# A change to a kernel

A Trainium2 kernel in raw Bass. Each change is traced through the code before it is run; then its result is given, and at the end why.

## The inputs

From the reference program:

~~~python
kernel_name = 'mk_adj_preln_d1_adj_256_a331c0'
_drawn_inputs = setup_inputs
def setup_inputs(seed: int = 0):
    np.random.seed(seed)
    _w = jnp.asarray
    def _rec_inputs():
        import jax
        import jax.numpy as jnp
        _gk = jax.random.key(seed)
        x = -0.0005146 + 1 * jax.random.normal(jax.random.fold_in(_gk, 1), (8, 2048, 256), jnp.float32)
        _w = (1.0 + jnp.arange(2048, dtype=jnp.float32)) ** -0.5
        _w = _w / _w.mean()
        _pij = jnp.clip(0.00195312 * _w[:, None] * _w[None, :], 0.0, 1.0)
        _a = jax.random.uniform(jax.random.fold_in(_gk, 2), (8, 2048, 2048)) < _pij
        adj = _a.astype(jnp.int32)
        return x, adj
    x, adj = _rec_inputs()
    def _L0_gnn_setup():
        import jax, jax.numpy as jnp
        import numpy as np
        B, N, C, OUT, S = (4, 2048, 256, 256, 25)
        DENSITY = 0.008
        key = jax.random.key(seed)
        kA, kX, kW = jax.random.split(key, 3)
        A = jax.random.bernoulli(kA, DENSITY, (B, N, N)).astype(jnp.int32)
        X = jax.random.normal(kX, (B, N, C), dtype=jnp.float32)
        W = jax.random.normal(kW, (2 * C, OUT), dtype=jnp.float32) * np.float32(1.0 / np.sqrt(2 * C))
        b = jnp.zeros((OUT,), dtype=jnp.float32)
        return {'A': A, 'X': X, 'W': W, 'b': b}
    _L0_gnn_all = _L0_gnn_setup()
    _L0_gnn_in = {k: v for k, v in _L0_gnn_all.items() if k in ('W', 'b', )}
    del _L0_gnn_all
    return {
        "x": x,
        "adj": adj,
        "L0_gnn_W": _L0_gnn_in["W"],
        "L0_gnn_b": _L0_gnn_in["b"],
    }
def setup_inputs(seed=0):
    import zlib
    import numpy as np
    out = dict(_drawn_inputs(seed))
    spreads = {'L0_gnn_b': (0.0, 0.1)}
    factors = {}
    for name, (base, spread) in spreads.items():
        noise = np.random.default_rng([zlib.crc32(name.encode()), seed]).standard_normal(out[name].shape)
        drawn = base * np.exp(spread * noise) if base else spread * noise
        out[name] = jnp.asarray(drawn.astype(out[name].dtype))
    for name, factor in factors.items():
        out[name] = (out[name] * factor).astype(out[name].dtype)
    return out
~~~

## The kernel

This version passes the check below. Parts that the changes do not touch are left out, as marked.

~~~python
from contextlib import ExitStack
import concourse.bass as bass
from concourse import mybir
ALU = mybir.AluOpType
ACT = mybir.ActivationFunctionType
F32 = mybir.dt.float32
BF16 = mybir.dt.bfloat16
I32 = mybir.dt.int32
U32 = mybir.dt.uint32
I16 = mybir.dt.int16
U16 = mybir.dt.uint16
I8 = mybir.dt.int8
# ... lines 13 to 18 left out
QT = 4
RING_A, RING_B = 8, 2
SINGLE = 8
RING_ADJ, RING_AGG = 3, 3
# ... lines 23 to 25 left out
def value(batch, per_batch, more):
    return batch * per_batch + more
def due(level):
    return not isinstance(level, int) or level > 0
# ... lines 30 to 40 left out
def build(nc, x, adj, w, b, out):
    B, N, C = x.shape
    OUT = w.shape[1]
    NT = N // P
    NQ = NT // QT
# ... lines 46 to 63 left out
    with ExitStack() as ctx:
# ... lines 65 to 71 left out
        before = sb("before", [P, P], BF16)
# ... lines 73 to 89 left out
        adj_in = sb("adj_in", [P, RING_ADJ, N], I32)
# ... lines 91 to 147 left out
        x_landed = [sem(f"x_landed{i}") for i in range(NQ)]
        adj_landed = [sem(f"adj_landed{i}") for i in range(RING_ADJ)]
# ... lines 150 to 172 left out
        gathered_first = sem("gathered_first")
        gathered = [sem(f"gathered{i}") for i in range(RING_A)]
        slot_maxed = sem("slot_maxed")
        group_step = sem("group_step")
        rest_maxed = sem("rest_maxed")
        scattered = [sem(f"scattered{i}") for i in range(NQ)]
        agg_landed = [sem(f"agg_landed{i}") for i in range(NQ)]
        h_ready = sem("h_ready")
        turned = sem("turned")
        joined = sem("joined")
        y_ready = sem("y_ready")
        y_copied = sem("y_copied")
        y_added = sem("y_added")
        out_stored = [sem(f"out_stored{i}") for i in range(NQ)]
        passed_pool, passed_dve, passed_act, passed_pe = [sem(f"passed_{e}") for e in ("pool", "dve", "act", "pe")]
        block = ctx.enter_context(nc.Block())
        @block.sync
        def _(sp):
            sp.dma_start(w_sb[:, :, :], w.rearrange("(k p) n -> p k n", p=P)).then_inc(const_landed, 16)
            sp.dma_start(b_sb[:, :], b.rearrange("(a n) -> a n", a=1)).then_inc(const_landed, 16)
            def load_x(nb, par, q):
                if due(level := value(nb, 16, -16)):
                    sp.wait_ge(out_stored[q], level)
                sp.dma_start(xs[:, par, q * QT:(q + 1) * QT, :],
                             x_rows[nb, :, q * QT:(q + 1) * QT, :]).then_inc(x_landed[q], 16)
            def load_adj(nb, t0, t1):
                for t in range(t0, t1):
                    if due(level := value(nb, NT, user_before(t, RING_ADJ, NT) + 1)):
# ... lines 201 to 224 stand in the diff
            iteration(B - 3, 1)
            iteration(B - 2, 0, with_next=False)
            sp.wait_ge(bits_stored, B * 16)
            for s in out_stored:
                sp.wait_ge(s, B * 16)
            for s in h_stored:
                sp.wait_ge(s, B * 16 * NQ)
            for s in scattered:
                sp.wait_ge(s, B * 16 * QT)
        @block.gpsimd
        def _(pool):
            g = nc.gpsimd
            g.iota(iota_i[:, :], pattern=[[1, P]], base=0, channel_multiplier=0).then_inc(const_pool, 1)
            g.iota(position[:, :], pattern=[[1, N]], base=0, channel_multiplier=0).then_inc(const_pool, 1)
            g.iota(row_in_tile[:, :], pattern=[[0, 1]], base=0, channel_multiplier=1,
                   allow_small_or_imprecise_dtypes=True).then_inc(const_pool, 1)
            g.memset(ident[:, :], 0.0).then_inc(const_pool, 1)
            g.memset(before[:, :], 0.0).then_inc(const_pool, 1)
            pool.wait_ge(const_pool, 5)
            g.affine_select(out=ident[:, :], in_=ident[:, :], compare_op=ALU.not_equal, fill=1.0, base=0,
                            pattern=[[-1, P]], channel_multiplier=1).then_inc(const_pool, 1)
            g.affine_select(out=before[:, :], in_=before[:, :], compare_op=ALU.is_ge, fill=1.0, base=0,
                            pattern=[[-1, P]], channel_multiplier=1).then_inc(const_pool, 1)
            def gather(dst, par, column, s):
                pool.indirect_dma_start(dst, None, h_dram[par], bass.IndirectOffsetOnAxis(ap=column, axis=0),
                                        bounds_check=N - 1, oob_is_err=False).then_inc(s, 16)
            def past_two(n, one):
                one(2)
# ... lines 253 to 280 left out
            def scatter(b_, par):
                pool.wait_ge(slot_maxed, value(b_, NSLOT, NSLOT))
                pool.sem_inc(passed_pool, 1)
                pool.wait_ge(turned, value(b_, NT, CREDIT - NT))
# ... lines 285 to 290 left out
            def first_slot(i, par):
                n = pool.value_load(n_tiles[0:1, par, S - 1:S], min_val=0, max_val=NT)
                def one(t):
                    if t % QT == 0:
                        pool.wait_ge(agg_zeroed, value(i, NQ, t // QT + 1))
# ... lines 296 to 313 left out
                        one(1)
                    with pool.If(n > 2):
                        if k > RING_B:
                            pool.wait_ge(slot_maxed, value(i, NSLOT, k - RING_B))
                            pool.sem_inc(passed_pool, 1)
                        past_two(n, one)
                    pool.sem_inc(passed_pool, 1)
            def four_slots(i, par, g):
                k0 = SINGLE + 1 + 4 * g
                n = pool.value_load(n_tiles[0:1, par, S - 1 - k0:S - k0], min_val=0, max_val=NT)
                def four(t):
                    for k in range(k0, k0 + 4):
                        gather(buf_a[:, (k - 1) % RING_A, t, :], par, idx[:, par, k, t:t + 1],
                               gathered[(k - 1) % RING_A])
                with pool.If(n > 0):
                    pool.wait_ge(slot_maxed, value(i, NSLOT, k0 + 3 - RING_A))
                    pool.sem_inc(passed_pool, 1)
                    four(0)
                    with pool.If(n > 1):
                        four(1)
                    with pool.If(n > 2):
                        for k in range(k0, k0 + 4):
                            if k - RING_B < k0:
                                pool.wait_ge(slot_maxed, value(i, NSLOT, min(k - RING_B, k0 - 1)))
                            else:
                                pool.wait_ge(rest_maxed, pool.snap(rest_done, min_val=0, max_val=60000) + (k - RING_B - k0 + 1))
                            pool.sem_inc(passed_pool, 1)
                            past_two(n, lambda t: gather(buf_b[:, k % RING_B, t - 2, :], par, idx[:, par, k, t:t + 1],
# ... lines 342 to 348 stand in the diff
                    pool.wait_ge(s, value(i, 16 * NQ, 16 * NQ))
                    pool.sem_inc(passed_pool, 1)
                first_slot(i, par)
                pool.wait_ge(bufs_zeroed, value(i, 1, 1))
                pool.sem_inc(passed_pool, 1)
                for k in range(1, SINGLE + 1):
# ... lines 355 to 362 stand in the diff
            rest_done = pool.alloc_register("rest_done")
            pool.reg_mov(rest_done, 0)
            heavy(0, 0)
            iteration(0, 0)
            with pool.Fori(0, B // 2 - 1) as pair:
                iteration(pair * 2 + 1, 1)
                iteration(pair * 2 + 2, 0)
            iteration(B - 1, 1, with_next=False)
        @block.scalar
        def _(act):
            a = nc.scalar
            act.wait_ge(const_dve, 10)
            act.wait_ge(const_landed, 32)
            def zero_bufs(i):
                if due(level := value(i, NSLOT, 0)):
                    act.wait_ge(slot_maxed, level)
                    act.sem_inc(passed_act, 1)
                zb = zeros[:, :].unsqueeze(1)
                a.activation(buf_a[:, :, :, :].rearrange("p r t c -> p (r t) c"),
                             zb.to_broadcast([P, RING_A * 2, C]), ACT.Copy)
                a.activation(buf_b[:, :, :, :].rearrange("p r t c -> p (r t) c"),
                             zb.to_broadcast([P, RING_B * (NT - 2), C]), ACT.Copy).then_inc(bufs_zeroed, 1)
            def zero_agg(i):
                for q in range(NQ):
                    if due(level := value(i, 16 * QT, 0)):
                        act.wait_ge(scattered[q], level)
                    a.activation(agg[:, q * QT:(q + 1) * QT, :],
                                 zeros[:, :].unsqueeze(1).to_broadcast([P, QT, C]),
                                 ACT.Copy).then_inc(agg_zeroed, 1)
            def sign_tile(nb, t):
                if t % QT == 0:
                    if due(level := value(nb, NQ, t // QT - 1)):
                        act.wait_ge(signs_used, level)
                        act.sem_inc(passed_act, 1)
                act.wait_ge(adj_landed[t % RING_ADJ],
                            value(nb, 16 * len(range(t % RING_ADJ, NT, RING_ADJ)), 16 * (t // RING_ADJ) + 16))
                a.activation(
                    signs[:, t // QT % 2, t % QT, :].rearrange("p (w j e) -> p w e j", j=8, e=4),
                    adj_in[:, t % RING_ADJ, :].rearrange("p (w e j) -> p w e j", e=4, j=8),
                    ACT.Sign).then_inc(signed, 1)
            def store_bits(nb):
                act.wait_ge(bits_packed, value(nb, NQ, NQ))
                act.sem_inc(passed_act, 1)
                if due(level := value(nb, 1, 0)):
                    act.wait_ge(idx_ready, level)
                    act.sem_inc(passed_act, 1)
                act.dma_start(bits_rows, bits[:, :, :]).then_inc(bits_stored, 16)
            def norm(nb, par, half):
                t0, t1 = half * NT // 2, (half + 1) * NT // 2
                act.wait_ge(stats_ready, value(nb, 2, half + 1))
                a.activation(std[:, t0:t1], mean_var[:, t0:t1, 1], ACT.Sqrt, bias=eps[:, :]).then_inc(std_ready, 1)
                if due(level := value(nb, NSLOT, -NSLOT)):
                    act.wait_ge(slot_maxed, level)
                    act.sem_inc(passed_act, 1)
                act.wait_ge(norm_ready, value(nb, 2, half + 1))
                act.sem_inc(passed_act, 1)
                for pair_t in range(t0 // 2, t1 // 2):
                    if due(level := value(nb, 16 * NQ, 16 * (pair_t // 2))):
                        act.wait_ge(h_stored[pair_t % 2], level)
                        act.sem_inc(passed_act, 1)
                    for t in range(2 * pair_t, 2 * pair_t + 2):
                        a.activation(h_out[:, pair_t % 2, t % 2, :], xs[:, par, t, :], ACT.Relu,
                                     bias=shift[:, par, t:t + 1], scale=rstd[:, par, t:t + 1]).then_inc(h_written, 1)
                    act.wait_ge(h_written, value(nb, NT, 2 * pair_t + 2))
                    act.sem_inc(passed_act, 1)
                    act.dma_start(h_rows[par][:, 2 * pair_t:2 * pair_t + 2, :],
                                  h_out[:, pair_t % 2, :, :]).then_inc(h_stored[pair_t % 2], 16)
            def load_agg(b_, par, q):
                if q == 0:
                    for s in scattered:
                        act.wait_ge(s, value(b_, 16 * QT, 16 * QT))
                        act.sem_inc(passed_act, 1)
                act.wait_ge(y_added, value(b_, NQ, user_before(q, RING_AGG, NQ) + 1 + CREDIT))
                act.sem_inc(passed_act, 1)
                act.dma_start(agg_in[:, q % RING_AGG, :, :], agg_rows[par][:, q * QT:(q + 1) * QT, :]).then_inc(agg_landed[q], 16)
            def h_again(b_, par, t):
                act.wait_ge(turned, value(b_, NT, t - 1 + CREDIT))
                a.activation(h_tile[:, t % 2, :], xs[:, par, t, :], ACT.Relu, bias=shift[:, par, t:t + 1],
                             scale=rstd[:, par, t:t + 1]).then_inc(h_ready, 1)
            def join(b_, t):
                act.wait_ge(y_ready, value(b_, NT, t - 1 + CREDIT))
                act.wait_ge(turned, value(b_, NT, t + 1 + CREDIT))
                act.sem_inc(passed_act, 1)
                a.activation(joined_t[:, t % 2, :], turned_ps[t % 2][:, :], ACT.Copy).then_inc(joined, 1)
            def relu_y(b_, t):
                act.wait_ge(y_ready, value(b_, NT, t + 1 + CREDIT))
                a.activation(agg_in[:, t // QT % RING_AGG, t % QT, :], y_ps[t % 2][:, :], ACT.Relu).then_inc(y_copied, 1)
            def store_out(b_, par, q):
                act.wait_ge(y_added, value(b_, NQ, q + 1 + CREDIT))
# ... lines 452 to 458 stand in the diff
                for t in range(q * QT, (q + 1) * QT):
# ... lines 460 to 467 stand in the diff
            def iteration(i, par, with_a=True, with_next=True, with_b=True, with_c=True):
                other = 1 - par
                with_next = with_a and with_next
                if with_b:
                    zero_bufs(i)
                    zero_agg(i)
# ... lines 474 to 502 stand in the diff
            with act.Fori(0, B // 2 - 2) as pair:
                iteration(pair * 2 + 1, 1)
                iteration(pair * 2 + 2, 0)
            iteration(B - 3, 1)
            iteration(B - 2, 0, with_next=False)
            iteration(B - 1, 1, with_a=False)
            iteration(B, 0, with_a=False, with_b=False)
        @block.tensor
        def _(pe):
            pe.wait_ge(const_pool, 7)
            pe.wait_ge(const_dve, 10)
            pe.wait_ge(const_landed, 32)
            def turn(b_, t):
                pe.wait_ge(joined, value(b_, NT, t - 1 + CREDIT))
                pe.wait_ge(h_ready, value(b_, NT, t + 1))
                pe.sem_inc(passed_pe, 1)
                if t % QT == 0:
                    pe.wait_ge(agg_landed[t // QT], value(b_, 16, 16))
                    pe.sem_inc(passed_pe, 1)
                for c in range(KC):
                    src = h_tile[:, t % 2, c * P:(c + 1) * P] if c < 2 else agg_in[:, t // QT % RING_AGG, t % QT, (c - 2) * P:(c - 1) * P]
                    last = nc.tensor.transpose(turned_ps[t % 2][:, c * P:(c + 1) * P], src, ident[:, :])
                last.then_inc(turned, 1)
            def multiply(b_, t):
                pe.wait_ge(y_copied, value(b_, NT, t - 1 + CREDIT))
                pe.wait_ge(joined, value(b_, NT, t + 1 + CREDIT))
                pe.sem_inc(passed_pe, 1)
                nc.tensor.matmul(y_ps[t % 2][:, :], ones_f[0:1, 0:P], b_sb[:, :], start=True, stop=False)
                for c in range(KC):
# ... lines 532 to 549 stand in the diff
                        last = nc.tensor.matmul(
                            ranked_ps[:, d * COLS:(d + 1) * COLS], select[:, s % 2, d * P:(d + 1) * P],
                            carried[:, s, :], start=(s == 0 and d == 0), stop=(s == NT - 1), skip_group_check=True)
# ... lines 553 to 567 stand in the diff
            total_first = dve.alloc_register("total_first")
            totals = [dve.alloc_register(f"total{i}") for i in range(RING_A)]
            rest_done = dve.alloc_register("rest_done")
            heavy_total = dve.alloc_register("heavy_total")
            heavy_done = dve.alloc_register("heavy_done")
            for r in (total_first, *totals, rest_done, heavy_total, heavy_done):
                dve.reg_mov(r, 0)
            def read(r):
                return dve.snap(r, min_val=0, max_val=60000)
            v.memset(zeros[:, :], 0.0)
            v.memset(ones_f[:, :], 1.0)
            v.memset(ones_bf[:, :], 1.0)
            v.memset(eps[:, :], EPS)
            for i in range(GROUP):
                v.memset(bit_of[:, i:i + 1], 1 << i)
                v.memset(pick[:, i:i + 1], (1 << (7 + i)) | 127)
                v.memset(bit_late[:, i:i + 1], float(GROUP - i))
            for t in range(NT):
                ins = v.memset(tile_no[:, t:t + 1], float(t))
            ins.then_inc(const_dve, 1)
            dve.wait_ge(const_pool, 7)
            v.tensor_copy(group_no[:, :], iota_i[:, :]).then_inc(const_dve, 1)
            dve.wait_ge(const_dve, 2)
            v.tensor_scalar(group_late[:, :], group_no[:, :], -65536.0, 65536.0 * (NG - 1), ALU.mult,
                            ALU.add).then_inc(const_dve, 1)
            v.tensor_scalar(counts_down[:, :], group_no[:, 0:NV], -1.0, float(S), ALU.mult,
                            ALU.add).then_inc(const_dve, 1)
            for t in range(NT):
# ... lines 596 to 600 left out
            def pack_quad(nb, q):
                def step(n):
                    return value(nb, PACK * NQ, PACK * q + n)
# ... lines 604 to 606 left out
                if due(level := value(nb, NQ, q)):
                    dve.wait_ge(found_ready, level)
# ... lines 609 to 619 left out
                if q == 0:
                    if due(level := value(nb, 16, 0)):
                        dve.wait_ge(bits_stored, level)
# ... lines 623 to 637 left out
                    ins = v.max(top_groups[:, t, :], keys[:, t, :])
                ins.then_inc(pack_step, 1)
                dve.wait_ge(pack_step, step(6))
                v.tensor_tensor(cand[:, :, :, :].rearrange("p t g i -> p (t g) i"),
                                top_groups[:, :, :].rearrange("p t g -> p (t g)").unsqueeze(2).to_broadcast([P, QT * 8, GROUP]),
                                pick[:, :].unsqueeze(1).to_broadcast([P, QT * 8, GROUP]),
                                ALU.bitwise_and).then_inc(pack_step, 1)
                dve.wait_ge(pack_step, step(7))
                dve.sem_inc(passed_dve, 1)
                for t in range(QT):
                    ins = v.max(found[:, q * QT + t, :], cand[:, t, :, :].rearrange("p g i -> p (g i)"))
                ins.then_inc(found_ready, 1)
            NORM = 6
            def norm_stats(nb, par, half):
                t0, t1 = half * NT // 2, (half + 1) * NT // 2
                for q in range(2 * half, 2 * half + 2):
                    dve.wait_ge(x_landed[q], value(nb, 16, 16))
                    dve.sem_inc(passed_dve, 1)
                for t in range(t0, t1):
                    ins = v.bn_stats(stats[:, t, :], xs[:, par, t, :])
                ins.then_inc(norm_step, 1)
                if due(level := value(nb, 2, half - 1)):
                    dve.wait_ge(std_ready, level)
                    dve.sem_inc(passed_dve, 1)
                dve.wait_ge(norm_step, value(nb, NORM, 3 * half + 1))
                dve.sem_inc(passed_dve, 1)
                for t in range(t0, t1):
                    ins = v.bn_aggr(mean_var[:, t, :], stats[:, t, :])
# ... lines 666 to 672 stand in the diff
                v.reciprocal(rstd[:, par, t0:t1], std[:, t0:t1]).then_inc(norm_step, 1)
                dve.wait_ge(norm_step, value(nb, NORM, 3 * half + 2))
                v.scalar_tensor_tensor(shift[:, par, t0:t1], mean_var[:, t0:t1, 0], -1.0, rstd[:, par, t0:t1], ALU.mult,
                                       ALU.mult).then_inc(norm_step, 1)
                dve.wait_ge(norm_step, value(nb, NORM, 3 * half + 3))
                dve.sem_inc(norm_ready, 1)
            RANK = 34
            def count_rows(nb, steps):
                f2 = found[:, :, :].rearrange("p t k -> p (t k)")
                dve.wait_ge(found_ready, value(nb, NQ, NQ))
                dve.sem_inc(passed_dve, 1)
                v.tensor_copy(found_f[:, :], f2).then_inc(found_step, steps.up())
                dve.wait_ge(found_step, steps.now)
                dve.sem_inc(passed_dve, 1)
                v.tensor_scalar(found_f[:, :].bitcast(I32), found_f[:, :].bitcast(I32), 23, None,
                                     ALU.logical_shift_right).then_inc(found_step, steps.up())
                v.tensor_scalar(f2, f2, 127, None, ALU.bitwise_and).then_inc(found_step, steps.up())
                dve.wait_ge(found_step, steps.now)
                dve.sem_inc(passed_dve, 1)
                if due(level := value(nb, NT, 0)):
                    dve.wait_ge(carried_step, level)
                v.tensor_copy(carried[:, :, 0:LIGHT], found[:, :, :]).then_inc(found_step, steps.up())
                v.tensor_scalar(carried[:, :, LIGHT:2 * LIGHT],
                                     found_f[:, :].bitcast(I32).rearrange("p (t k) -> p t k", k=8),
                                     -133.0, 0.0, ALU.add, ALU.max).then_inc(found_step, steps.up())
                half = bits[:, :, :].rearrange("p t w -> p (t w)").bitcast(U16)
                pa, pb = pop_a, pop_b
                v.tensor_scalar(pa, half, 1, 0x5555, ALU.logical_shift_right, ALU.bitwise_and).then_inc(found_step, steps.up())
# ... lines 701 to 737 left out
                if due(level := value(nb, 1, 0)):
                    dve.wait_ge(hist_ready, level)
# ... lines 740 to 742 left out
            def rank_rows(nb, steps):
                dve.wait_ge(hist_ready, value(nb, 1, 1))
                v.tensor_tensor_scan(cum[:, :], ones_f[:, :], total_ps[:, :], 0.0, ALU.mult, ALU.add).then_inc(found_step, steps.up())
                dve.wait_ge(found_step, steps.now)
                dve.sem_inc(passed_dve, 1)
                v.tensor_tensor(spot[:, :], cum[:, :], total_ps[:, :], ALU.subtract).then_inc(found_step, steps.up())
                dve.wait_ge(found_step, steps.now)
                dve.sem_inc(passed_dve, 1)
                v.tensor_tensor(spot[:, :], spot[:, :], before_ps[:, :], ALU.add).then_inc(found_step, steps.up())
                dve.wait_ge(found_step, steps.now)
                dve.sem_inc(passed_dve, 1)
                v.tensor_tensor(spot[:, :], spot[:, :], onehot[:, :, :].rearrange("p v t -> p (v t)"), ALU.mult).then_inc(found_step, steps.up())
                dve.wait_ge(found_step, steps.now)
                dve.sem_inc(passed_dve, 1)
                v.tensor_reduce(rank[:, :], spot[:, :].rearrange("p (v t) -> p t v", v=NV), AX_X, ALU.add).then_inc(found_step, steps.up())
                dve.wait_ge(found_step, steps.now)
                dve.sem_inc(passed_dve, 1)
            def select_rows(nb, s0, s1):
                for s in range(s0, s1):
                    if due(level := value(nb, NT, s - 1)):
                        dve.wait_ge(carried_step, level)
                    v.tensor_scalar(select[:, s % 2, :], position[:, :], rank[:, s:s + 1], None,
                                    ALU.is_equal).then_inc(select_ready, 1)
            def index_rows(nb, par, steps):
                for s in scattered:
                    if due(level := value(nb, 16 * QT, -16 * QT)):
                        dve.wait_ge(s, level)
# ... lines 770 to 875 left out
            def heavy_rows(i, par):
                n = dve.value_load(n_tiles[0:1, par, S:S + 1], min_val=0, max_val=NT // 2)
                dve.reg_add(heavy_total, heavy_total, n * 32)
                with dve.If(n > 0):
                    dve.wait_ge(heavy_landed, read(heavy_total))
                    dve.sem_inc(passed_dve, 1)
                    with dve.Fori(0, n) as d:
# ... lines 883 to 889 left out
            def slot(i, par, k):
                n = dve.value_load(n_tiles[0:1, par, S - 1 - k:S - k], min_val=0, max_val=NT)
                if k == 1:
                    n0 = dve.value_load(n_tiles[0:1, par, S - 1:S], min_val=0, max_val=NT)
                    dve.reg_add(total_first, total_first, n0 * 16)
                    dve.wait_ge(agg_zeroed, value(i, NQ, NQ))
                    dve.sem_inc(passed_dve, 1)
                    dve.wait_ge(bufs_zeroed, value(i, 1, 1))
                    dve.sem_inc(passed_dve, 1)
                    with dve.If(n0 > 0):
                        dve.wait_ge(gathered_first, read(total_first))
                        dve.sem_inc(passed_dve, 1)
                total = totals[(k - 1) % RING_A]
                dve.reg_add(total, total, n * 16)
                if due(level := value(i, NSLOT, k - 1)):
                    dve.wait_ge(slot_maxed, level)
                    dve.sem_inc(passed_dve, 1)
                with dve.If(n > 0):
                    dve.wait_ge(gathered[(k - 1) % RING_A], read(total))
                    dve.sem_inc(passed_dve, 1)
                    with dve.If(n > 1):
                        with dve.If(n > 2):
                            with dve.If(n > 4):
                                with dve.If(n > 8):
                                    maxed(8, NT, k)
                                maxed(4, 8, k)
                            maxed(2, 4, k)
                        maxed(1, 2, k)
                    dve.sem_inc(passed_dve, 1)
                maxed(0, 1, k).then_inc(slot_maxed, 1)
# ... lines 920 to 932 left out
                            with dve.If(n > 4):
                                with dve.If(n > 8):
                                    maxed(8, NT, k0 + j)
                                maxed(4, 8, k0 + j)
                            maxed(2, 4, k0 + j).then_inc(rest_maxed, 1)
                            dve.reg_add(rest_done, rest_done, 1)
                            dve.wait_ge(rest_maxed, read(rest_done))
                            dve.sem_inc(passed_dve, 1)
                    for j in range(4):
                        dve.wait_ge(gathered[r + j], read(totals[r + j]))
                        dve.sem_inc(passed_dve, 1)
                def fold(t):
                    return v.tensor_tensor(buf_a[:, r:r + 2, t, :], buf_a[:, r:r + 2, t, :], buf_a[:, r + 2:r + 4, t, :],
                                           ALU.max)
                with dve.If(n > 1):
                    fold(1)
                fold(0).then_inc(group_step, 1)
                dve.wait_ge(group_step, value(i, 2 * NGRP, 2 * g4 + 1))
                dve.sem_inc(passed_dve, 1)
                with dve.If(n > 1):
                    maxed(1, 2, k0)
                maxed(0, 1, k0).then_inc(group_step, 1)
                dve.wait_ge(group_step, value(i, 2 * NGRP, 2 * g4 + 2))
                dve.sem_inc(passed_dve, 1)
                with dve.If(n > 1):
                    maxed(1, 2, k0 + 1)
                maxed(0, 1, k0 + 1).then_inc(slot_maxed, 4)
            def add_x(b_, par, q):
# ... lines 961 to 1009 stand in the diff
                if with_a:
                    norm_stats(nb, other, 1)
                if with_b:
                    four_slots(i, par, 1)
                if with_a:
                    norm_scale(nb, other, 1)
                if with_b:
                    four_slots(i, par, 2)
# ... lines 1018 to 1028 stand in the diff
def kernel(**inputs):
    import numpy as _np
    import concourse.bacc as _bacc
    from concourse import mybir as _mybir
    from concourse.bass_utils import run_bass_kernel_spmd as _run
    nc = _bacc.Bacc("TRN2", target_bir_lowering=False, num_devices=1)
    arrays, args = {}, []
    for name in _INS:
        a = _np.ascontiguousarray(inputs[name])
        arrays[f"in_{name}_dram"] = a
        args.append(nc.dram_tensor(f"in_{name}_dram", a.shape, _mybir.dt.from_np(a.dtype), kind="ExternalInput").ap())
    shape = tuple(inputs["x"].shape)
    args.append(nc.dram_tensor("out_dram", shape, _mybir.dt.float32, kind="ExternalOutput").ap())
    build(nc, *args)
    r = _run(nc, [arrays], core_ids=[0])
    return r.results[0]["out_dram"]
~~~

## The check

Each version is built for the chip and then run in the instruction-level simulator with its race detector on. The run must end, and the outputs must be finite and agree with the reference within bounds. A version can fail by a data race, a semaphore race, a deadlock, NaN or inf, wrong values, a read of memory that it has not written, or a refusal by the build. The simulator fills memory that was never written with NaN and refuses most reads of bytes that still belong to an earlier tile.

## Change 1, to the kernel above

~~~diff
--- before.py
+++ after.py
@@ -201,24 +201,27 @@
                         sp.wait_ge(signed, level)
                     sp.dma_start(adj_in[:, t % RING_ADJ, :], adj_rows[nb, t]).then_inc(adj_landed[t % RING_ADJ], 16)
             def iteration(i, par, with_next=True):
-                load_adj(i + 1, 8, NT)
                 if with_next:
-                    load_adj(i + 2, 0, 3)
+                    load_adj(i + 2, 0, 6)
                 load_x(i + 1, 1 - par, 0)
                 if with_next:
-                    load_adj(i + 2, 3, 5)
+                    load_adj(i + 2, 6, 8)
                 load_x(i + 1, 1 - par, 1)
                 if with_next:
-                    load_adj(i + 2, 5, 8)
+                    load_adj(i + 2, 8, 8 + RING_ADJ)
                 load_x(i + 1, 1 - par, 2)
+                if with_next:
+                    load_adj(i + 2, 8 + RING_ADJ, 9 + RING_ADJ)
                 load_x(i + 1, 1 - par, 3)
+                if with_next:
+                    load_adj(i + 2, 9 + RING_ADJ, NT)
             load_adj(0, 0, NT)
             for q in range(NQ):
                 load_x(0, 0, q)
             load_adj(1, 0, NT)
             for q in range(NQ):
                 load_x(1, 1, q)
-            load_adj(2, 0, 8)
+            load_adj(2, 0, NT)
             with sp.Fori(0, B // 2 - 2) as pair:
                 iteration(pair * 2 + 1, 1)
                 iteration(pair * 2 + 2, 0)
@@ -342,7 +345,7 @@
                                                          gathered[(k - 1) % RING_A]))
                         pool.reg_add(rest_done, rest_done, 4)
                     pool.sem_inc(passed_pool, 1)
-            def slots(i, par):
+            def iteration(i, par, with_next=True):
                 pool.wait_ge(idx_ready, value(i, 1, 1))
                 pool.sem_inc(passed_pool, 1)
                 for s in h_stored:
@@ -355,8 +358,6 @@
                     one_slot(i, par, k)
                 for g4 in range(NGRP):
                     four_slots(i, par, g4)
-            def iteration(i, par, with_next=True):
-                slots(i, par)
                 if with_next:
                     heavy(i + 1, 1 - par)
                 scatter(i, par)
@@ -452,7 +453,7 @@
                 act.sem_inc(passed_act, 1)
                 act.dma_start(out_rows[b_, :, q * QT:(q + 1) * QT, :],
                               xs[:, par, q * QT:(q + 1) * QT, :]).then_inc(out_stored[q], 16)
-            def quad_c(b_, par, q, sign_of=None, sign_t=0, signs_a_tile=0):
+            def quad_c(b_, par, q, sign_of=None, sign_t=0):
                 if 0 < q < NQ - 1:
                     load_agg(b_, par, q + 1)
                 h_again(b_, par, q * QT)
@@ -460,8 +461,8 @@
                     if t + 1 < (q + 1) * QT:
                         h_again(b_, par, t + 1)
                     join(b_, t)
-                    for n in range(signs_a_tile):
-                        sign_tile(sign_of, sign_t + t % QT * signs_a_tile + n)
+                    if sign_of is not None:
+                        sign_tile(sign_of, sign_t + t % QT)
                     if t > q * QT:
                         relu_y(b_, t - 1)
                 relu_y(b_, t)
@@ -474,29 +475,34 @@
                 if with_c:
                     load_agg(i - 1, other, 0)
                     load_agg(i - 1, other, 1)
-                    quad_c(i - 1, other, 0, i + 1, 8, 2 * with_a)
-                    quad_c(i - 1, other, 1)
+                    quad_c(i - 1, other, 0)
+                    quad_c(i - 1, other, 1, i + 2 if with_next else None, 0)
                     store_out(i - 1, other, 0)
-                    quad_c(i - 1, other, 2, i + 2, 0, 1 * with_next)
-                    store_out(i - 1, other, 1)
-                    quad_c(i - 1, other, 3, i + 2, 4, 1 * with_next)
-                    store_out(i - 1, other, 2)
-                elif with_a:
-                    for t in range(8, NT):
-                        sign_tile(i + 1, t)
-                if with_a:
-                    norm(i + 1, other, 0)
+                if with_a:
                     store_bits(i + 1)
                 if with_c:
+                    quad_c(i - 1, other, 2, i + 2 if with_next else None, 4)
+                    store_out(i - 1, other, 1)
+                    quad_c(i - 1, other, 3)
+                    store_out(i - 1, other, 2)
+                    if with_next:
+                        for t in range(8, 12):
+                            sign_tile(i + 2, t)
+                if with_a:
+                    norm(i + 1, other, 0)
+                if with_c:
                     store_out(i - 1, other, 3)
+                    if with_next:
+                        for t in range(12, NT):
+                            sign_tile(i + 2, t)
                 if with_a:
                     norm(i + 1, other, 1)
                 if not with_c and with_next:
-                    for t in range(8):
+                    for t in range(NT):
                         sign_tile(i + 2, t)
             act.sem_inc(joined, CREDIT)
             act.sem_inc(y_copied, CREDIT)
-            for t in range(8):
+            for t in range(NT):
                 sign_tile(0, t)
             iteration(-1, 1, with_b=False, with_c=False)
             iteration(0, 0, with_c=False)
@@ -532,18 +538,18 @@
                     last = nc.tensor.matmul(y_ps[t % 2][:, :], joined_t[:, t % 2, c * P:(c + 1) * P], w_sb[:, c, :],
                                             start=False, stop=(c == KC - 1))
                 last.then_inc(y_ready, 1)
-            def products(b_):
-                for q in range(NQ):
-                    for t in range(q * QT, (q + 1) * QT):
-                        turn(b_, t)
-                        if t % QT:
-                            multiply(b_, t - 1)
-                    multiply(b_, t)
-            def rank_rows(nb):
+            def products(b_, q):
+                for t in range(q * QT, (q + 1) * QT):
+                    turn(b_, t)
+                    if t % QT:
+                        multiply(b_, t - 1)
+                multiply(b_, t)
+            def histogram(nb):
                 pe.wait_ge(onehot_ready, value(nb, 1, 1))
                 flat = onehot[:, :, :].rearrange("p v t -> p (v t)")
                 nc.tensor.matmul(before_ps[:, :], before[:, :], flat, start=True, stop=True)
                 nc.tensor.matmul(total_ps[:, :], ones_bf[:, :], flat, start=True, stop=True).then_inc(hist_ready, 1)
+            def carry(nb):
                 for s in range(NT):
                     pe.wait_ge(select_ready, value(nb, NT, s + 1))
                     for d in range(NT):
@@ -553,15 +559,24 @@
                     last.then_inc(carried_step, 1)
             pe.sem_inc(turned, CREDIT)
             pe.sem_inc(y_ready, CREDIT)
-            rank_rows(0)
-            rank_rows(1)
+            def iteration(i, with_a=True):
+                products(i - 1, 0)
+                products(i - 1, 1)
+                if with_a:
+                    histogram(i + 1)
+                products(i - 1, 2)
+                if with_a:
+                    carry(i + 1)
+                products(i - 1, 3)
+            histogram(0)
+            carry(0)
+            histogram(1)
+            carry(1)
             with pe.Fori(0, B // 2 - 1) as pair:
-                products(pair * 2)
-                rank_rows(pair * 2 + 2)
-                products(pair * 2 + 1)
-                rank_rows(pair * 2 + 3)
-            products(B - 2)
-            products(B - 1)
+                iteration(pair * 2 + 1)
+                iteration(pair * 2 + 2)
+            iteration(B - 1, with_a=False)
+            iteration(B, with_a=False)
         @block.vector
         def _(dve):
             v = nc.vector
@@ -666,7 +681,7 @@
                 ins.then_inc(stats_ready, 1)
             def norm_scale(nb, par, half):
                 t0, t1 = half * NT // 2, (half + 1) * NT // 2
-                if due(level := value(nb, NT, -NT)):
+                if due(level := value(nb, NT, t1 - 2 * NT)):
                     dve.wait_ge(h_ready, level)
                     dve.sem_inc(passed_dve, 1)
                 dve.wait_ge(std_ready, value(nb, 2, half + 1))
@@ -961,49 +976,55 @@
                 dve.wait_ge(y_copied, value(b_, NT, (q + 1) * QT + CREDIT))
                 quad = xs[:, par, q * QT:(q + 1) * QT, :]
                 v.tensor_tensor(quad, quad, agg_in[:, q % RING_AGG, :, :], ALU.add).then_inc(y_added, 1)
-            def iteration(i, par, with_a=True, with_b=True, with_c=True):
+            def iteration(i, par, with_a=True, with_next=True, with_b=True, with_c=True):
                 nb, other = i + 1, 1 - par
+                with_next = with_a and with_next
                 steps = Steps(nb * RANK)
                 if with_a:
-                    pack_quad(nb, 0)
-                    pack_quad(nb, 1)
                     pack_quad(nb, 2)
                     pack_quad(nb, 3)
+                    if not with_c:
+                        norm_stats(nb, other, 0)
+                        norm_scale(nb, other, 0)
+                    count_rows(nb, steps)
                 if with_b:
                     slot(i, par, 1)
                 if with_c:
                     add_x(i - 1, other, 0)
+                if with_a:
+                    rank_rows(nb, steps)
                 if with_b:
                     slot(i, par, 2)
                 if with_c:
                     add_x(i - 1, other, 1)
                 if with_a:
-                    count_rows(nb, steps)
+                    select_rows(nb, 0, NT // 2)
                 if with_b:
                     slot(i, par, 3)
+                if with_a:
+                    select_rows(nb, NT // 2, NT)
                 if with_c:
                     add_x(i - 1, other, 2)
-                if with_a:
-                    rank_rows(nb, steps)
                 if with_b:
                     slot(i, par, 4)
-                if with_a:
-                    norm_stats(nb, other, 0)
+                if with_next:
+                    pack_quad(nb + 1, 0)
                 if with_b:
                     slot(i, par, 5)
+                if with_a:
+                    index_rows(nb, other, steps)
+                    if with_c:
+                        norm_stats(nb, other, 0)
+                if with_b:
+                    slot(i, par, 6)
+                if with_a and with_c:
+                    norm_scale(nb, other, 0)
                 if with_c:
                     add_x(i - 1, other, 3)
-                if with_a:
-                    select_rows(nb, 0, NT // 2)
-                if with_b:
-                    slot(i, par, 6)
-                if with_a:
-                    norm_scale(nb, other, 0)
-                    select_rows(nb, NT // 2, NT)
                 if with_b:
                     slot(i, par, 7)
-                if with_a:
-                    index_rows(nb, other, steps)
+                if with_next:
+                    pack_quad(nb + 1, 1)
                 if with_b:
                     slot(i, par, 8)
                     four_slots(i, par, 0)
@@ -1018,11 +1039,15 @@
                     four_slots(i, par, 3)
                 if with_a:
                     heavy_rows(nb, other)
+            pack_quad(0, 0)
+            pack_quad(0, 1)
             iteration(-1, 1, with_b=False, with_c=False)
             iteration(0, 0, with_c=False)
-            with dve.Fori(0, B // 2 - 1) as pair:
+            with dve.Fori(0, B // 2 - 2) as pair:
                 iteration(pair * 2 + 1, 1)
                 iteration(pair * 2 + 2, 0)
+            iteration(B - 3, 1)
+            iteration(B - 2, 0, with_next=False)
             iteration(B - 1, 1, with_a=False)
             iteration(B, 0, with_a=False, with_b=False)
 _INS = ["x", "adj", "L0_gnn_W", "L0_gnn_b"]
~~~

### Trace

1. The hunks in order:
- SP: `iteration(i)` no longer loads adj batch i+1 tiles 8..15. It loads all of batch i+2 in pieces 0-6, 6-8, 8-11, 11-12, 12-16 between the `load_x` calls. The prologue loads all of batch 2. Touches `adj_in`, `adj_landed`, `signed`, `x_landed`, `out_stored`.
- Pool: `slots` is folded into `iteration`, with the order unchanged.
- ACT `quad_c`: one sign tile per product tile when `sign_of` is given.
- ACT `iteration`: signs of batch i+2 are spread over quads 1 and 2 and two later loops; `store_bits(i + 1)` moves ahead of `norm(i + 1, other, 0)`; the no-c branch signs all 16 tiles of i+2 at its end; the prologue signs all of batch 0.
- PE: `products` per quad; `rank_rows` is split into `histogram` and `carry`, placed between the quads.
- DVE `norm_scale`: the `h_ready` level becomes `t1 - 2 * NT`.
- DVE `iteration`: `pack_quad(nb, 0)` and `(nb, 1)` become `pack_quad(nb + 1, 0)` and `(nb + 1, 1)` under `with_next`. `count_rows`, `rank_rows`, `select_rows`, `index_rows` and the first norm half move. The prologue gains `pack_quad(0, 0)` and `(0, 1)`, and two iterations are peeled.

2. SP ring, steady state. RING_ADJ is 3. Tile 3 of batch i+2 reuses the slot of tile 0, so `load_adj(i + 2, 0, 6)` needs signs 0..2 of i+2, which ACT makes in quad_c 1. Could SP block before quad_c 1 has its tiles? Tiles 0..2 need only batch i+1 signed, and that now finishes in ACT iteration i-1; tile 3 follows sign 0. `load_x(..., 0)` waits for store_out 0, directly behind quad_c 1. Tiles 6 and 7 need signs 3 and 4; sign 4 needs tile 4, already issued. Tiles 8..10 need signs 5..7. Tile 11 needs sign 8, made after store_out 2, and `load_x(..., 2)` waits for exactly store_out 2. Tiles 12..15 need signs 9..12, and ACT reaches sign 12 after store_out 3. Closed by the `signed` levels.

3. SP prologue. Batch 0, x 0, batch 1, x 1 and batch 2 are issued in that order. Tiles of batch 1 need the later signs of batch 0. x 0 is issued before any batch 1 adj load, so x is not held behind it.

4. Pool. The body of `slots(i, par)` is now inline, with `heavy` and `scatter` after it. The instruction stream is the same.

5. `norm_scale` level. For nb = 3, half 0, the level is 3*16 + 8 - 32 = 24, so `h_again` of batch 1 has finished tiles 0..7. Columns 0..7 of `shift` and `rstd` at that parity are the ones overwritten. For half 1 the level is 32, all of batch 1. Exact.

6. PE order, steady state. Does `rank_rows(nb)` on DVE, which waits for `hist_ready`, sit behind anything PE needs? PE reaches `histogram(i + 1)` after products of quad 1. Those need `h_ready`, `joined`, `y_copied` from quad_c 1 and agg quads 0 and 1; no `add_x` of the current batch is needed. `carry` comes after quad 2. quad_c 2 loads agg quad 3, level 4b+1+CREDIT, which is `add_x(i - 1, other, 0)`, issued on DVE before `rank_rows`. `select_rows` then meets `carried_step`. No cycle. Bank placement of `before_ps`, `total_ps` and `ranked_ps` is in lines left out.

7. ACT against DVE, steady state. Sign 8 of i+2 needs `signs_used` to cover `pack_quad(nb + 1, 0)`, behind slot 4 on DVE. That pack needs `bits_stored` of nb, and ACT issues `store_bits` before quad_c 2. Sign 12 needs `pack_quad(nb + 1, 1)`, behind slot 7; before it DVE needs norm half 0 (ACT does that first) and add_x 3 (quad_c 3 is done). Then `norm(i + 1, other, 1)` follows on ACT. This closes only because with_c puts signs 0..7 of i+2 in quads 1 and 2, ahead of both norms.

8. Without c those early signs do not exist. Does DVE still pack batch i+2 before its norm half 1? By hand for i = -1, first the prologue: ACT signs tiles 0..15 of batch 0. Tile 8 has level 0*4 + 2 - 1 = 1 on `signs_used`, and tile 12 has level 2. DVE runs `pack_quad(0, 0)` and `pack_quad(0, 1)` first, so both are met, and `signed` reaches 16.

9. ACT iteration(-1), with_b and with_c False, with_a and with_next True: `store_bits(0)` waits for `bits_packed` 4. `norm(0, 0, 0)` waits for `stats_ready` 1. `norm(0, 0, 1)` waits for `stats_ready` value(0, 2, 2) = 2. Only after that does `if not with_c and with_next: for t in range(NT): sign_tile(i + 2, t)` sign batch 1.

10. DVE iteration(-1): `pack_quad(0, 2)`, `pack_quad(0, 3)`, then under `if not with_c` `norm_stats(nb, other, 0)` and `norm_scale(nb, other, 0)`. `stats_ready` is 1. ACT answers `std_ready` 1 after `store_bits(0)`, and DVE goes on. `count_rows(0)`, `rank_rows(0)` (PE runs `histogram(0)`), and `select_rows` 0..15 with `carry(0)` all complete.

11. Next on DVE comes `if with_next: pack_quad(nb + 1, 0)`, that is `pack_quad(1, 0)`. `bits_stored` 16 is met. It packs the signs of batch 1 tiles 0..3, which only `sign_tile(1, 0..3)` writes, raising `signed` from 16 to 20. The lines of `pack_quad` with the wait for `signed` are left out, but the pack must consume those signs and `signed` is what each sign activation raises. The other producer-side waits on it are SP's.

12. Could DVE reach the second half of norm first? `norm_stats(nb, other, 1)` is printed after slot 8 and `four_slots(i, par, 0)`, hence after `pack_quad(nb + 1, 0)` and `pack_quad(nb + 1, 1)`. Only half 0 was moved up for the no-c case. So `stats_ready` stays at 1 while DVE waits for `signed`.

13. The cycle: ACT waits in `norm(0, 0, 1)` for `stats_ready` 2, whose increment lies behind `pack_quad(1, 0)` on DVE; `pack_quad(1, 0)` waits for signs that ACT issues behind `norm(0, 0, 1)`. The Trainium skill, on the PSUM buffer, gives ScalarE and VectorE queues as strict FIFO, so neither passes its own blocked instruction. SP and PE do not touch `stats_ready`, and Pool is itself waiting for idx and h.

14. In the old order iteration(-1) on DVE packed only batch 0, so norm half 1 came before any need for batch 1's signs. The new order removed that.

15. Remaining places: whether `index_rows` reads scratch that `pack_quad(nb + 1, 0)` overwrites lies in lines left out. It would be met later anyway.

16. Weighing: the cycle is certain on every schedule and is met in the very first iteration, before any output. Forecast: the run stops with ACT and DVE waiting on each other. The one unprinted link is the `signed` wait inside `pack_quad`, without which the unchanged pack would itself have been unordered with the signs.

Verdict before the run: it deadlocks (chance of passing: 4 in 100).

### Result

The version deadlocked.

~~~text
DeadlockException: Deadlock detected!
simulate(): machine quiescent with 42 timeline(s) still parked — deadlock:
  core 0 I-13293: parked on SemWait { wait: SyncWait { sync_type: semaphore, id: 123, ant_name: Some("stats_ready"), wait_mode: sem_ge_imm, wait_value: Some(2), wait_reg: None }, receive_overhead_ns: 8 }
  core 0 I-15507: parked on SemWait { wait: SyncWait { sync_type: semaphore, id: 117, ant_name: Some("onehot_ready"), wait_mode: sem_ge_imm, wait_value: Some(2), wait_reg: None }, receive_overhead_ns: 29 }
~~~

## Trying a fix

Steps 12 and 13 found it: `stats_ready` 2 is ACT in `norm(0, 0, 1)`; `onehot_ready` 2 is PE in `histogram(1)`, a follower. Only two of 42 parked timelines are printed. Without c, DVE must run norm half 1 before `pack_quad(nb + 1, 0)`, which also keeps x waits ahead.

~~~diff
--- before.py
+++ after.py
@@ -987,4 +987,6 @@
                         norm_stats(nb, other, 0)
                         norm_scale(nb, other, 0)
+                        norm_stats(nb, other, 1)
+                        norm_scale(nb, other, 1)
                     count_rows(nb, steps)
                 if with_b:
@@ -1029,9 +1031,9 @@
                     slot(i, par, 8)
                     four_slots(i, par, 0)
-                if with_a:
+                if with_a and with_c:
                     norm_stats(nb, other, 1)
                 if with_b:
                     four_slots(i, par, 1)
-                if with_a:
+                if with_a and with_c:
                     norm_scale(nb, other, 1)
                 if with_b:
~~~

ACT finishes both norms before signing batch i+2, and DVE now feeds both before packing it. The waits on `x_landed[2]` and `x_landed[3]` also precede `pack_quad(1, 1)`, so sign 12 of batch 1 orders `load_x(1, 1, q)` behind them; moving only ACT's signs would lose that. Per-half counts are unchanged. What remains is scratch shared by `pack_quad(nb + 1, 0)` and `index_rows`, or a hidden steady-state fault in lines left out. A pass is likelier than not. Chance of passing: 79 in 100.

The patched version passed the check.

The run confirms that the patch cures the fault; the patched version was not run on a chip. It gives up the spread of norm half 1 behind the packs and slots, in iterations -1 and 0 only. Moving the signs loop of ACT ahead of `norm(i + 1, other, 1)` is another place to mend, but no run tested it, nor the loss of x order forecast for it. That order rests on the `signs_used` increments, in lines left out.

## Why change 1 failed

The rule that decides the case is the Trainium skill's strict FIFO for ScalarE and VectorE, on its page about the PSUM buffer, applied to the program order of both engines. A wait on one engine may not stand ahead of work that the other engine needs before it can raise the awaited count. Before the change, both norm halves of `iteration(-1)` on DVE needed no sign of batch 1. A chip would hang as well.

The trace in hindsight. The forecast was right. Steps 9 to 13 decided it and hold. The recounts of steps 5, 8 and 9 hold as well: `h_ready` levels 24 and 32, `signs_used` levels 1 and 2, and `stats_ready` 2.

The result bears out step 10, that `count_rows` and the carry of batch 0 were done. Step 11 rested on the left-out `signed` wait, which the message does not print; the repair's cure supports it. Step 13's word that Pool waits for idx and h leaves aside `heavy(0, 0)`, whose lines are left out. The patched version keeps the steady order of steps 2, 6 and 7, and its pass bears them out in the simulator, as it does for the scratch doubt of step 15.

To carry over. When work for the next batch is moved earlier on one engine, run the prologue iterations with their flags off on both engines, and check that the partner engine issues that work's inputs before any wait which the moved engine answers only afterwards.
